# A change to a kernel

A Trainium2 kernel in raw Bass. Each change is traced through the code before it is run; then its result is given, and at the end why.

## The reference

~~~python
import numpy as np
import jax
import jax.numpy as jnp
def _softmax(x, axis=-1):
    return jax.nn.softmax(x, axis=axis)
def _gelu(x):
    return jax.nn.gelu(x, approximate=True)
def _silu(x):
    return jax.nn.silu(x)
def _sigmoid(x):
    return jax.nn.sigmoid(x)
def _layernorm(x, axis=-1, eps=1e-05):
    m = jnp.mean(x, axis=axis, keepdims=True)
    v = jnp.var(x, axis=axis, keepdims=True)
    return (x - m) / jnp.sqrt(v + eps)
def _scatter_add(tgt, idx, src, axis=0):
    return tgt.at[idx].add(src)
def _segment_sum(src, seg, n):
    return jax.ops.segment_sum(src, seg, n)
kernel_name = 'mk_adj_resnorm_d1_adj_r2_01b828'
def setup_inputs(seed: int=0):
    np.random.seed(seed)
    _w = jnp.asarray
    def _rec_inputs():
        import jax
        import jax.numpy as jnp
        _gk = jax.random.key(seed)
        x = -0.0005207 + 1.001 * jax.random.normal(jax.random.fold_in(_gk, 1), (8192, 128), jnp.float32)
        _a = jax.random.bernoulli(jax.random.fold_in(_gk, 2), 0.000488281, (8192, 8192))
        _a = jnp.logical_or(_a, jnp.eye(8192, dtype=bool))
        _af = _a.astype(jnp.float32)
        _af = _af * jax.random.uniform(jax.random.fold_in(_gk, 3), (8192, 8192), jnp.float32, 0.05, 1)
        adj = _af
        return (x, adj)
    x, adj = _rec_inputs()
    def _L0_gnn_setup():
        import jax, jax.numpy as jnp
        import numpy as np
        N, IN_C, OUT_C = (4096, 128, 128)
        key = jax.random.key(seed)
        k1, k2, k3 = jax.random.split(key, 3)
        x = jax.random.normal(k1, (N, IN_C), dtype=jnp.float32)
        adj = jax.random.uniform(k2, (N, N), dtype=jnp.float32)
        limit = float(np.sqrt(6.0 / (IN_C + OUT_C)))
        weight = jax.random.uniform(k3, (IN_C, OUT_C), dtype=jnp.float32, minval=-limit, maxval=limit)
        bias = jnp.zeros((OUT_C,), dtype=jnp.float32)
        return {'x': x, 'adj': adj, 'weight': weight, 'bias': bias}
    _L0_gnn_all = _L0_gnn_setup()
    _L0_gnn_in = {k: v for k, v in _L0_gnn_all.items() if k in ('weight', 'bias')}
    del _L0_gnn_all
    return {'x': x, 'adj': adj, 'L0_gnn_weight': _L0_gnn_in['weight'], 'L0_gnn_bias': _L0_gnn_in['bias']}
def reference(x, adj, L0_gnn_weight, L0_gnn_bias):
    import jax
    import jax.numpy as jnp
    def _L0_gnn_ref(x, adj, weight, bias):
        import jax, jax.numpy as jnp
        import numpy as np
        N, IN_C, OUT_C = (4096, 128, 128)
        deg = jnp.sum(adj, axis=1)
        d = deg ** (-0.5)
        d = jnp.where(jnp.isinf(d), 0.0, d)
        adj_norm = d[:, None] * adj * d[None, :]
        support = x @ weight
        out = adj_norm @ support + bias
        return out
    x = _layernorm(x + _L0_gnn_ref(x, adj, L0_gnn_weight, L0_gnn_bias), axis=-1)
    return x
_drawn_inputs = setup_inputs
def setup_inputs(seed=0):
    import zlib
    import numpy as np
    out = dict(_drawn_inputs(seed))
    spreads = {'L0_gnn_bias': (0.0, 0.1)}
    factors = {}
    for name, (base, spread) in spreads.items():
        noise = np.random.default_rng([zlib.crc32(name.encode()), seed]).standard_normal(out[name].shape)
        drawn = base * np.exp(spread * noise) if base else spread * noise
        out[name] = jnp.asarray(drawn.astype(out[name].dtype))
    for name, factor in factors.items():
        out[name] = (out[name] * factor).astype(out[name].dtype)
    return out
~~~

## The kernel

This version passes the check below.

~~~python
import concourse.bass as bass
from concourse import mybir
from contextlib import ExitStack
def normalized_adjacency_layernorm(nc, adj_t, x, x_t, weight, bias, parked, out):
    f32 = mybir.dt.float32
    f32r = mybir.dt.float32r
    ALU = mybir.AluOpType
    ACT = mybir.ActivationFunctionType
    P = 128
    N, C = x.shape
    TILE = adj_t.shape[-1]
    KB = TILE // P
    NT = N // TILE
    CELLS = KB * TILE
    EPS = 1e-5
    F32_MAX = 3.4028234e38
    BAND = 3
    RING = 6
    LEAD = 6
    PIECES = 2
    PK = KB // PIECES
    IN_FLIGHT = 3
    BANKS = 6
    SCALED_IN_SLOT = CELLS // (KB * C)
    PIECE_SLOTS = 2 * IN_FLIGHT // PIECES
    OWN, LENT_BY_SCALED = "own", "scaled"
    PLACES = [(0, NT - 1), (OWN, NT), (1, NT - 1), (2, NT - 1), (LENT_BY_SCALED, NT - SCALED_IN_SLOT)]
    assert len(PLACES) == BAND + 2 and PIECE_SLOTS == 3
    def finds_a_place(row, col):
        return col - row == BAND + 1 and col < PLACES[row % (BAND + 2)][1]
    def waiting_columns(row):
        return [j for j in range(NT - 1, row - 1, -1) if j - row <= BAND or finds_a_place(row, j)]
    def load_order(row):
        lead = min(LEAD, row)
        only_summed = [j for j in range(NT - 1, row, -1) if j not in waiting_columns(row)]
        waiting = waiting_columns(row)
        at_once = list(range(row - 1, -1, -1))
        return only_summed + at_once[:lead] + waiting + at_once[lead:]
    def at_once(row):
        return list(range(row - 1, -1, -1))
    def waited_for(col):
        return [i for i in range(col + 1) if col in waiting_columns(i)]
    def held_back(row):
        return 0 if row < 6 else 1 if row < 12 else 2
    FIRST_DONE = min(i for i in range(NT) if len(waiting_columns(i)) == NT - i)
    PARKED = FIRST_DONE
    TURNS = NT + PARKED
    def row_of(turn):
        return turn if turn < NT else NT + PARKED - 1 - turn
    def second_columns(turn):
        row = row_of(turn)
        return [j for j in range(row, NT) if j not in waiting_columns(row)]
    def is_split(turn, col):
        return turn >= NT or (col == NT - 1 and turn >= FIRST_DONE)
    products = []
    for i in range(NT):
        products += [(i, j) for j in at_once(i)]
        products += [(k, i) for k in waited_for(i)]
    for t in range(NT, TURNS):
        products += [(t, j) for j in second_columns(t)]
    plain_no = {p: n for n, p in enumerate([p for p in products if not is_split(*p)])}
    split_products = [p for p in products if is_split(*p)]
    split_no = {p: n for n, p in enumerate(split_products)}
    first_of = {t: [p for p in products if p[0] == t][0] for t in range(TURNS)}
    last_of = {t: [p for p in products if p[0] == t][-1] for t in range(TURNS)}
    band_slot = [RING + d * (d + 1) // 2 for d in range(BAND + 1)]
    FIRST_PLACE = RING + (BAND + 1) * (BAND + 2) // 2
    SLOTS = FIRST_PLACE + len(PLACES)
    factor_no = {j: n for n, j in enumerate(dict.fromkeys(j for _, j in split_products))}
    takes_first = {j: [p for p in split_products if p[1] == j][0] for j in factor_no}
    FACTORS = len(factor_no)
    FACTORS_IN_SLOT = CELLS // (2 * KB * C)
    ADDS = NT - 1 + 2
    def adds_through(row, position):
        return row * ADDS + max(position, 1)
    loads, slot_of, load_count = [], {}, {}
    uses, free_after, last_in_slot = [0] * SLOTS, [(0, 0, 0)] * SLOTS, [None] * SLOTS
    def load(turn, col, slot, adds):
        uses[slot] += 1
        loads.append((turn, col, slot, free_after[slot]))
        slot_of[turn, col], load_count[turn, col] = slot, uses[slot]
        free_after[slot] = (adds, plain_no.get((turn, col), -1) + 1, PIECES * (split_no.get((turn, col), -1) + 1))
        if turn < NT:
            last_in_slot[slot] = (turn, col)
    second_pass = [(t, j) for t in range(NT, TURNS) for j in second_columns(t)]
    second_slots = []
    passing = 0
    for t in range(NT):
        for pos, j in enumerate(load_order(t)):
            if finds_a_place(t, j):
                load(t, j, FIRST_PLACE + t % (BAND + 2), adds_through(t, pos))
            elif 0 <= j - t <= BAND:
                load(t, j, band_slot[j - t] + t % (j - t + 1), adds_through(t, pos))
            else:
                load(t, j, passing % RING, adds_through(t, pos))
                passing += 1
            if j == t:
                for dist in range(NT - t, BAND + 1):
                    second_slots.append(band_slot[dist] + (t - 1 - dist) % (dist + 1))
                    load(*second_pass[len(second_slots) - 1], second_slots[-1], 0)
    second_slots += [slot_of[k, NT - 1] for k in waited_for(NT - 1)]
    for n in range(BAND * (BAND + 1) // 2, len(second_pass)):
        load(*second_pass[n], second_slots[n % len(second_slots)], 0)
    WHOLE, TURN_BACK, RESIDUAL, SQUARES, VARIANCE, SHIFT, STORE = 1, 2, 3, 4, 5, 6, 7
    APART = 4
    last_steps_from = []
    for e in range(NT):
        done = split_no[last_of[FIRST_DONE + e]]
        last_steps_from.append(max(done, last_steps_from[-1] + APART) if e else done)
    def now(step, n):
        return [e for e in range(NT) if last_steps_from[e] + step == n]
    ROUNDS = last_steps_from[-1] + STORE + 1
    with ExitStack() as ctx:
        def sb(name, shape, dt=f32):
            return ctx.enter_context(nc.sbuf_tensor(name, shape, dt))
        def ps(name, shape):
            return ctx.enter_context(nc.psum_tensor(name, shape, f32))
        def sem(name):
            return ctx.enter_context(nc.semaphore(name))
        with nc.sbuf_tensor("scaled_as_tiles", [P, NT // SCALED_IN_SLOT, CELLS], f32) as scaled_as_tiles:
            pass
        scaled = sb("scaled", [P, NT * KB, C])
        sums = sb("sums", [P, CELLS])
        folded = sb("folded", [P, TILE])
        tiles_waiting = sb("tiles_waiting", [P, FIRST_PLACE - RING + 1, CELLS])
        with nc.sbuf_tensor("pieces_as_tiles", [P, PIECE_SLOTS, CELLS], f32) as pieces_as_tiles:
            pass
        tile_hi = sb("tile_hi", [P, IN_FLIGHT, PK * TILE], f32r)
        tile_lo = sb("tile_lo", [P, IN_FLIGHT, PK * TILE], f32r)
        park_out = sb("park_out", [P, TILE])
        xt_in = sb("xt_in", [P, TILE])
        w_in = sb("w_in", [P, C])
        ident = sb("ident", [P, P])
        ones = sb("ones", [P, 1])
        minus_half = sb("minus_half", [P, KB])
        zeros = sb("zeros", [P, KB])
        degree = sb("degree", [P, NT, KB])
        d = sb("d", [P, NT, KB])
        is_inf = sb("is_inf", [P, KB], mybir.dt.int32)
        z_sum = sb("z_sum", [P, 2, KB])
        minus_mean = sb("minus_mean", [P, 2, KB])
        square_sum = sb("square_sum", [P, 2, KB])
        variance = sb("variance", [P, 2, KB])
        rstd = sb("rstd", [P, 2, KB])
        shift = sb("shift", [P, 2, KB])
        z = sums[:, 0:2 * TILE].rearrange("p (b i c) -> p b i c", b=2, c=C)
        x_in = sums[:, 2 * TILE:4 * TILE].rearrange("p (b i c) -> p b i c", b=2, c=C)
        squares = folded.rearrange("p (i c) -> p i c", c=C)
        park_in = xt_in
        bias_in = w_in
        with nc.sbuf_tensor("tiles_passing", [P, RING, CELLS], f32) as tiles_passing:
            pass
        factors = sb("factors", [P, FACTORS, 2, KB, C], f32r)
        whole_t = sb("whole_t", [P, 2, TILE])
        def in_slot(slot):
            if slot < RING:
                return tiles_passing[:, slot, :]
            if slot < FIRST_PLACE:
                return tiles_waiting[:, slot - RING, :]
            place = PLACES[slot - FIRST_PLACE][0]
            if place == OWN:
                return tiles_waiting[:, FIRST_PLACE - RING, :]
            if place == LENT_BY_SCALED:
                return scaled_as_tiles[:, NT // SCALED_IN_SLOT - 1, :]
            return pieces_as_tiles[:, place, :]
        def tile(t, j):
            return in_slot(slot_of[t, j])
        acc = [ps(f"acc{b}", [P, TILE]) for b in range(BANKS)]
        turned = [ps(f"turned{b}", [P, KB, C]) for b in range(2)]
        xw_ps = turned[0]
        degree_ps = turned[1][:, 0, 0:2 * KB].rearrange("p (b k) -> p b k", b=2)
        tile_loaded = [sem(f"tile_loaded{s}") for s in range(SLOTS)]
        xt_loaded = sem("xt_loaded")
        x_loaded = [sem(f"x_loaded{b}") for b in range(2)]
        y_stored = [sem(f"y_stored{b}") for b in range(2)]
        park_stored = sem("park_stored")
        park_loaded = sem("park_loaded")
        weight_loaded = sem("weight_loaded")
        bias_loaded = sem("bias_loaded")
        consts_set = sem("consts_set")
        ident_cleared = sem("ident_cleared")
        ident_ready = sem("ident_ready")
        added = sem("added")
        multiplied = sem("multiplied")
        piece_multiplied = sem("piece_multiplied")
        hi_ready = sem("hi_ready")
        lo_ready = sem("lo_ready")
        factor_hi_ready = sem("factor_hi_ready")
        factor_lo_ready = sem("factor_lo_ready")
        xw_product = sem("xw_product")
        xw_saved = sem("xw_saved")
        degree_product = sem("degree_product")
        degree_saved = sem("degree_saved")
        powered = sem("powered")
        masked = sem("masked")
        d_ready = sem("d_ready")
        scaled_ready = sem("scaled_ready")
        park_ready = sem("park_ready")
        whole_ready = sem("whole_ready")
        turned_back = sem("turned_back")
        xb_ready = sem("xb_ready")
        z_ready = sem("z_ready")
        mean_ready = sem("mean_ready")
        squared = sem("squared")
        variance_ready = sem("variance_ready")
        rstd_ready = sem("rstd_ready")
        shift_ready = sem("shift_ready")
        y_ready = sem("y_ready")
        rows_of = x.rearrange("(t k p) c -> t p k c", k=KB, p=P)
        out_rows = out.rearrange("(t k p) c -> t p k c", k=KB, p=P)
        def wait_loaded(eng, t, j):
            eng.wait_ge(tile_loaded[slot_of[t, j]], 16 * load_count[t, j])
        def wait_product(eng, t, j):
            if is_split(t, j):
                eng.wait_ge(piece_multiplied, PIECES * (split_no[t, j] + 1))
            else:
                eng.wait_ge(multiplied, plain_no[t, j] + 1)
        def wait_factor_memory(eng, j):
            wait_product(eng, *last_in_slot[factor_no[j] // FACTORS_IN_SLOT])
        def brings_factor(t, j):
            return (t, j) == takes_first[j]
        block = ctx.enter_context(nc.Block())
        @block.sync
        def _(sp):
            sp.dma_start(w_in[:, :], weight[:, :]).then_inc(weight_loaded, 16)
            for n, (t, j, slot, (adds, plain, pieces)) in enumerate(loads):
                if t < NT and j == load_order(t)[0]:
                    if t >= 1:
                        sp.wait_ge(xw_product, t)
                    sp.dma_start(xt_in[:, :], x_t[:, t * TILE:(t + 1) * TILE]).then_inc(xt_loaded, 16)
                if adds:
                    sp.wait_ge(added, adds)
                if plain:
                    sp.wait_ge(multiplied, plain)
                if pieces:
                    sp.wait_ge(lo_ready, pieces)
                sp.dma_start(in_slot(slot), adj_t[row_of(t), j]).then_inc(tile_loaded[slot], 16)
        @block.vector
        def _(dve):
            nc.vector.memset(ones[:, :], 1.0)
            nc.vector.memset(minus_half[:, :], -0.5)
            nc.vector.memset(zeros[:, :], 0.0).then_inc(consts_set, 1)
            def degree_guard(i):
                dve.wait_ge(powered, i + 1)
                nc.vector.tensor_scalar(is_inf[:, :], d[:, i, :], F32_MAX, None, ALU.is_gt
                                        ).then_inc(masked, 1)
                dve.wait_ge(masked, i + 1)
                nc.vector.copy_predicated(d[:, i, :], is_inf[:, :], zeros[:, :]).then_inc(d_ready, 1)
            def rest_of_factor(j):
                dve.wait_ge(factor_hi_ready, factor_no[j] + 1)
                wait_factor_memory(dve, j)
                nc.vector.tensor_tensor(factors[:, factor_no[j], 1], scaled[:, j * KB:(j + 1) * KB, :],
                                        factors[:, factor_no[j], 0].bitcast(f32), ALU.subtract
                                        ).then_inc(factor_lo_ready, 1)
            def rest_of_piece(t, j, q):
                m = PIECES * split_no[t, j] + q
                dve.wait_ge(hi_ready, m + 1)
                wait_loaded(dve, t, j)
                if m >= IN_FLIGHT:
                    dve.wait_ge(piece_multiplied, m - IN_FLIGHT + 1)
                span = slice(q * PK * TILE, (q + 1) * PK * TILE)
                nc.vector.tensor_tensor(tile_lo[:, m % IN_FLIGHT, :], tile(t, j)[:, span],
                                        tile_hi[:, m % IN_FLIGHT, :].bitcast(f32), ALU.subtract
                                        ).then_inc(lo_ready, 1)
            for i in range(NT):
                order = load_order(i)
                for pos in range(1, NT):
                    for j in (order[0:2] if pos == 1 else order[pos:pos + 1]):
                        wait_loaded(dve, i, j)
                    before = tile(i, order[0]) if pos == 1 else sums[:, :]
                    if i + pos > 1:
                        dve.wait_ge(added, adds_through(i, pos) - 1)
                    nc.vector.tensor_tensor(sums[:, :], before, tile(i, order[pos]), ALU.add).then_inc(added, 1)
                    if pos == 1 and i >= 1:
                        degree_guard(i - 1)
                dve.wait_ge(added, (i + 1) * ADDS - 2)
                nc.vector.tensor_tensor(sums[:, 0:2 * TILE], sums[:, 0:2 * TILE], sums[:, 2 * TILE:4 * TILE],
                                        ALU.add).then_inc(added, 1)
                dve.wait_ge(added, (i + 1) * ADDS - 1)
                if i >= 1:
                    dve.wait_ge(degree_product, i)
                nc.vector.tensor_tensor(folded[:, :], sums[:, 0:TILE], sums[:, TILE:2 * TILE], ALU.add
                                        ).then_inc(added, 1)
            degree_guard(NT - 1)
            def whole(e):
                t = FIRST_DONE + e
                wait_product(dve, *last_of[t])
                if e >= 2:
                    dve.wait_ge(turned_back, e - 1)
                if t < NT:
                    nc.vector.tensor_copy(whole_t[:, e % 2, :], acc[t % BANKS][:, :]
                                          ).then_inc(whole_ready, 1)
                else:
                    dve.wait_ge(park_loaded, 16 * (t - NT + 1))
                    nc.vector.tensor_tensor(whole_t[:, e % 2, :], acc[t % BANKS][:, :], park_in[:, :], ALU.add
                                            ).then_inc(whole_ready, 1)
            def residual(e):
                b, r = e % 2, row_of(FIRST_DONE + e)
                dve.wait_ge(xb_ready, e + 1)
                dve.wait_ge(turned_back, e + 1)
                if e >= 2:
                    dve.wait_ge(y_stored[b], 16 * (e // 2))
                for k in range(KB):
                    nc.vector.scalar_tensor_tensor(z[:, b, k, :], turned[b][:, k, :], d[:, r, k:k + 1],
                                                   x_in[:, b, k, :], ALU.mult, ALU.add,
                                                   accum_out=z_sum[:, b, k:k + 1]).then_inc(z_ready, 1)
                dve.wait_ge(z_ready, KB * (e + 1))
                nc.vector.tensor_scalar(minus_mean[:, b, :], z_sum[:, b, :], -1.0 / C, None, ALU.mult
                                        ).then_inc(mean_ready, 1)
            def deviation(e):
                b = e % 2
                dve.wait_ge(squared, KB * (e + 1))
                nc.vector.tensor_scalar(variance[:, b, :], square_sum[:, b, :], 1.0 / C, EPS,
                                        ALU.mult, ALU.add).then_inc(variance_ready, 1)
            def mean_shift(e):
                b = e % 2
                dve.wait_ge(rstd_ready, e + 1)
                nc.vector.tensor_tensor(shift[:, b, :], minus_mean[:, b, :], rstd[:, b, :], ALU.mult
                                        ).then_inc(shift_ready, 1)
            for n in range(split_no[FIRST_DONE, NT - 1], ROUNDS):
                if n < len(split_products):
                    t, j = split_products[n]
                    if brings_factor(t, j):
                        rest_of_factor(j)
                    for q in range(PIECES):
                        rest_of_piece(t, j, q)
                for step, do in ((WHOLE, whole), (RESIDUAL, residual), (VARIANCE, deviation),
                                 (SHIFT, mean_shift)):
                    for e in now(step, n):
                        do(e)
        @block.gpsimd
        def _(pool):
            nc.gpsimd.memset(ident[:, :], 0.0).then_inc(ident_cleared, 1)
            pool.wait_ge(ident_cleared, 1)
            nc.gpsimd.affine_select(out=ident[:, :], in_=ident[:, :], compare_op=ALU.not_equal, fill=1.0,
                                    base=0, pattern=[[-1, P]], channel_multiplier=1).then_inc(ident_ready, 1)
            pool.wait_ge(consts_set, 1)
            for i in range(NT):
                pool.wait_ge(degree_saved, i + 1)
                nc.gpsimd.tensor_tensor(d[:, i, :], degree[:, i, :], minus_half[:, :], ALU.pow
                                        ).then_inc(powered, 1)
            pool.wait_ge(bias_loaded, 16)
            for e in range(NT):
                pool.wait_ge(x_loaded[e % 2], 16 * (e // 2 + 1))
                nc.gpsimd.tensor_tensor(x_in[:, e % 2], x_in[:, e % 2],
                                        bias_in[:, None, :].to_broadcast([P, KB, C]), ALU.add
                                        ).then_inc(xb_ready, 1)
                pool.wait_ge(variance_ready, e + 1)
                nc.gpsimd.tensor_tensor(rstd[:, e % 2, :], variance[:, e % 2, :], minus_half[:, :], ALU.pow
                                        ).then_inc(rstd_ready, 1)
        @block.scalar
        def _(act):
            def round_factor(j):
                wait_factor_memory(act, j)
                act.wait_ge(scaled_ready, KB * (j + 1))
                nc.scalar.activation(factors[:, factor_no[j], 0], scaled[:, j * KB:(j + 1) * KB, :], ACT.Copy
                                     ).then_inc(factor_hi_ready, 1)
            def round_piece(t, j, q):
                m = PIECES * split_no[t, j] + q
                wait_loaded(act, t, j)
                if m >= IN_FLIGHT:
                    act.wait_ge(piece_multiplied, m - IN_FLIGHT + 1)
                span = slice(q * PK * TILE, (q + 1) * PK * TILE)
                nc.scalar.activation(tile_hi[:, m % IN_FLIGHT, :], tile(t, j)[:, span], ACT.Copy
                                     ).then_inc(hi_ready, 1)
            def load_rows(e):
                act.dma_start(x_in[:, e % 2], rows_of[row_of(FIRST_DONE + e)]).then_inc(x_loaded[e % 2], 16)
            for i in range(NT):
                act.wait_ge(xw_product, i + 1)
                nc.scalar.activation(scaled[:, i * KB:(i + 1) * KB, :], xw_ps[:, :, :], ACT.Copy
                                     ).then_inc(xw_saved, 1)
                act.wait_ge(degree_product, i + 1)
                nc.scalar.activation(degree[:, i, :], degree_ps[:, i % 2, :], ACT.Copy).then_inc(degree_saved, 1)
                act.wait_ge(d_ready, i + 1)
                act.wait_ge(xw_saved, i + 1)
                for k in range(KB):
                    nc.scalar.activation(scaled[:, i * KB + k, :], scaled[:, i * KB + k, :], ACT.Copy,
                                         scale=d[:, i, k:k + 1]).then_inc(scaled_ready, 1)
                for r in range(FIRST_DONE):
                    if last_of[r] == (r, i):
                        wait_product(act, r, i)
                        if r > 0:
                            act.wait_ge(park_stored, 16 * r)
                        nc.scalar.activation(park_out[:, :], acc[r % BANKS][:, :], ACT.Copy
                                             ).then_inc(park_ready, 1)
                        act.wait_ge(park_ready, r + 1)
                        act.dma_start(parked[r], park_out[:, :]).then_inc(park_stored, 16)
            act.wait_ge(xw_product, NT)
            act.dma_start(bias_in[:, :], bias.rearrange("(a c) -> a c", a=1).to_broadcast([P, C])
                          ).then_inc(bias_loaded, 16)
            act.wait_ge(degree_product, NT)
            load_rows(0)
            load_rows(1)
            def load_parked(t):
                if t == NT:
                    act.wait_ge(park_stored, 16 * PARKED)
                else:
                    act.wait_ge(whole_ready, t - FIRST_DONE)
                act.dma_start(park_in[:, :], parked[row_of(t)]).then_inc(park_loaded, 16)
            def squares_of(e):
                b = e % 2
                act.wait_ge(mean_ready, e + 1)
                for k in range(KB):
                    nc.scalar.activation(squares[:, k, :], z[:, b, k, :], ACT.Square,
                                         bias=minus_mean[:, b, k:k + 1],
                                         accum_out=square_sum[:, b, k:k + 1]).then_inc(squared, 1)
                if e + 2 < NT:
                    load_rows(e + 2)
            def store(e):
                b = e % 2
                act.wait_ge(squared, KB * (e + 1))
                act.wait_ge(shift_ready, e + 1)
                for k in range(KB):
                    nc.scalar.activation(z[:, b, k, :], z[:, b, k, :], ACT.Identity,
                                         bias=shift[:, b, k:k + 1], scale=rstd[:, b, k:k + 1]
                                         ).then_inc(y_ready, 1)
                act.wait_ge(y_ready, KB * (e + 1))
                act.dma_start(out_rows[row_of(FIRST_DONE + e)], z[:, b]).then_inc(y_stored[b], 16)
            load_parked(NT)
            for n in range(split_no[FIRST_DONE, NT - 1], ROUNDS):
                if n < len(split_products):
                    t, j = split_products[n]
                    if brings_factor(t, j):
                        round_factor(j)
                    for q in range(PIECES):
                        round_piece(t, j, q)
                for e in now(SQUARES, n):
                    squares_of(e)
                for e in now(STORE, n):
                    store(e)
                for e in now(WHOLE + 1, n):
                    if NT - FIRST_DONE <= e < NT - 1:
                        load_parked(FIRST_DONE + e + 1)
            for b in range(2):
                act.wait_ge(y_stored[b], 16 * (NT // 2))
        @block.tensor
        def _(pe):
            def xw(i):
                pe.wait_ge(xt_loaded, 16 * (i + 1))
                if i == 0:
                    pe.wait_ge(weight_loaded, 16)
                if i >= 1:
                    pe.wait_ge(xw_saved, i)
                for k in range(KB):
                    last = nc.tensor.matmul(xw_ps[:, k, :], xt_in[:, k * P:(k + 1) * P],
                                            w_in[:, :], start=True, stop=True)
                last.then_inc(xw_product, 1)
            def degrees(i):
                pe.wait_ge(added, (i + 1) * ADDS)
                if i == 0:
                    pe.wait_ge(consts_set, 1)
                if i >= 2:
                    pe.wait_ge(degree_saved, i - 1)
                for m in range(KB):
                    last = nc.tensor.matmul(degree_ps[:, i % 2, m:m + 1], folded[:, m * P:(m + 1) * P],
                                            ones[:, :], start=True, stop=True)
                last.then_inc(degree_product, 1)
            def multiply(t, j):
                first, last = (t, j) == first_of[t], (t, j) == last_of[t]
                if first and t >= BANKS:
                    before = t - BANKS
                    if before < FIRST_DONE:
                        pe.wait_ge(park_ready, before + 1)
                    else:
                        pe.wait_ge(whole_ready, before - FIRST_DONE + 1)
                if is_split(t, j):
                    multiply_split(t, j, first, last)
                    return
                wait_loaded(pe, t, j)
                pe.wait_ge(scaled_ready, KB * (j + 1))
                for k in range(KB):
                    mm = nc.tensor.matmul(acc[t % BANKS][:, :], scaled[:, j * KB + k, :],
                                          tile(t, j)[:, k * TILE:(k + 1) * TILE],
                                          start=(first and k == 0), stop=(last and k == KB - 1))
                mm.then_inc(multiplied, 1)
            def multiply_split(t, j, first, last):
                pe.wait_ge(factor_lo_ready, factor_no[j] + 1)
                bank = acc[t % BANKS][:, :]
                for q in range(PIECES):
                    m = PIECES * split_no[t, j] + q
                    pe.wait_ge(hi_ready, m + 1)
                    for k in range(PK):
                        hi, lo = (factors[:, factor_no[j], part, q * PK + k, :] for part in (0, 1))
                        moving = tile_hi[:, m % IN_FLIGHT, k * TILE:(k + 1) * TILE]
                        nc.tensor.matmul(bank, lo, moving, start=(first and q == 0 and k == 0), stop=False)
                        nc.tensor.matmul(bank, hi, moving, start=False, stop=False)
                    pe.wait_ge(lo_ready, m + 1)
                    for k in range(PK):
                        mm = nc.tensor.matmul(bank, factors[:, factor_no[j], 0, q * PK + k, :],
                                              tile_lo[:, m % IN_FLIGHT, k * TILE:(k + 1) * TILE],
                                              start=False, stop=(last and q == PIECES - 1 and k == PK - 1))
                    mm.then_inc(piece_multiplied, 1)
            def turn_back(e):
                pe.wait_ge(whole_ready, e + 1)
                if e >= 2:
                    pe.wait_ge(z_ready, KB * (e - 1))
                else:
                    pe.wait_ge(xw_saved, NT)
                if e == 0:
                    pe.wait_ge(ident_ready, 1)
                for k in range(KB):
                    last = nc.tensor.transpose(turned[e % 2][:, k, :], whole_t[:, e % 2, k * P:(k + 1) * P],
                                               ident[:, :])
                last.then_inc(turned_back, 1)
            for i in range(NT):
                xw(i)
                early = len(at_once(i)) - held_back(i)
                for j in at_once(i)[:early]:
                    multiply(i, j)
                degrees(i)
                for j in at_once(i)[early:]:
                    multiply(i, j)
                if i < NT - 1:
                    for k in waited_for(i):
                        multiply(k, i)
            for n in range(split_no[FIRST_DONE, NT - 1], ROUNDS):
                if n < len(split_products):
                    multiply(*split_products[n])
                for e in now(TURN_BACK, n):
                    turn_back(e)
def kernel(x, adj, L0_gnn_weight, L0_gnn_bias):
    import numpy as np
    import concourse.bacc as bacc
    from concourse import mybir
    from concourse.bass_utils import run_bass_kernel_spmd
    tile, part = 512, 128
    n, c = x.shape
    nt, kb = n // tile, tile // part
    adj = np.asarray(adj)
    x = np.ascontiguousarray(x)
    adj_t = np.ascontiguousarray(
        adj.reshape(nt, tile, nt, kb, part).transpose(0, 2, 4, 3, 1)).reshape(nt, nt, part, kb * tile)
    arrays = {
        "adj_t": adj_t, "x": x, "x_t": np.ascontiguousarray(x.T),
        "weight": np.ascontiguousarray(L0_gnn_weight), "bias": np.ascontiguousarray(L0_gnn_bias),
    }
    nc = bacc.Bacc("TRN2", target_bir_lowering=False, num_devices=1)
    aps = {name: nc.dram_tensor(name, a.shape, mybir.dt.from_np(a.dtype), kind="ExternalInput").ap()
           for name, a in arrays.items()}
    aps["adj_t"] = aps["adj_t"].rearrange("i j p (k r) -> i j p k r", k=kb)
    parked = nc.dram_tensor("parked", (nt, part, tile), mybir.dt.float32, kind="Internal").ap()
    out = nc.dram_tensor("out", (n, c), mybir.dt.float32, kind="ExternalOutput").ap()
    normalized_adjacency_layernorm(nc, aps["adj_t"], aps["x"], aps["x_t"], aps["weight"], aps["bias"], parked, out)
    result = run_bass_kernel_spmd(nc, [arrays], core_ids=[0])
    return result.results[0]["out"]
~~~

## The check

Each version is built for the chip and then run in the instruction-level simulator with its race detector on. The run must end, and the outputs must be finite and agree with the reference within bounds. A version can fail by a data race, a semaphore race, a deadlock, NaN or inf, wrong values, a read of memory that it has not written, or a refusal by the build. The simulator fills memory that was never written with NaN and refuses most reads of bytes that still belong to an earlier tile.

## Change 1, to the kernel above

~~~diff
--- before.py
+++ after.py
@@ -101,7 +101,7 @@
     second_slots += [slot_of[k, NT - 1] for k in waited_for(NT - 1)]
     for n in range(BAND * (BAND + 1) // 2, len(second_pass)):
         load(*second_pass[n], second_slots[n % len(second_slots)], 0)
-    WHOLE, TURN_BACK, RESIDUAL, SQUARES, VARIANCE, SHIFT, STORE = 1, 2, 3, 4, 5, 6, 7
+    WHOLE, TURN_BACK, RESIDUAL, SQUARES, VARIANCE, SHIFT, STORE = 1, 2, 4, 6, 8, 9, 10
     APART = 4
     last_steps_from = []
     for e in range(NT):
~~~

### Trace

**Step 1. The diff.** One hunk changes the round offsets. WHOLE=1 and TURN_BACK=2 stay. RESIDUAL goes 3→4, SQUARES 4→6, VARIANCE 5→8, SHIFT 6→9, STORE 7→10. This moves `residual`, `deviation`, `mean_shift` (VectorE) and `squares_of`, `store` (ScalarE) between rounds and lengthens `ROUNDS`. It touches `z`, `x_in`, `turned`, the statistics buffers, and the semaphores `xb_ready`, `variance_ready`, `rstd_ready`, `y_stored`, `x_loaded`, `z_ready`. `APART = 4` and the GpSimd loop are unchanged.

**Step 2. Constants.** TILE=512, KB=4, NT=16. Row 11 finds a place for column 15 (11 % 5 = 1, limit 16), so FIRST_DONE=11. Split products 0..4 are (11,15)..(15,15). The second pass adds 1,3,3,4,5,6,7,8,9,10,11 products, 72 in all. `done` is 0,1,2,3,4,5,8,11,15,20,26,33,41,50,60,71. `last_steps_from` is 0,4,8,...,52 for e=0..13, then 60 and 71. `ROUNDS` = 71+10+1 = 82, so `store(15)` at round 81 is still emitted.

**Step 3. New rounds.**
- e=0: whole 1, turn_back 2, residual 4, squares 6, deviation 8, shift 9, store 10.
- e=1: whole 5, turn_back 6, residual 8, squares 10, deviation 12.
- e=2: whole 9, turn_back 10, residual 12.

Round 8 now holds both `residual(1)` and `deviation(0)` on VectorE. With the old offsets `deviation(0)` stood at round 5 and `residual(1)` at round 7.

**Step 4. Is a double buffer reused too early?** `residual(2)` at round 12 overwrites `z[:, 0]` after `dve.wait_ge(y_stored[b], 16 * (e // 2))`, and `store(0)` is issued at round 10, so that wait can be met. `turn_back(2)` waits `z_ready >= KB * (e - 1)` = 4, given by `residual(0)` at round 4. `load_rows(2)` in `squares_of(0)` overwrites `x_in[:, 0]` after `act.wait_ge(mean_ready, 1)`. The `mean_ready` increment follows `z_ready >= 4`, so the reads of `x_in[:, 0]` are complete. All three reuses are guarded by explicit waits.

**Step 5. Can `x_loaded[0]` be met by the wrong increment?** GpSimd waits for 16, then raises `xb_ready` to 1. That leads through `residual(0)` to `mean_ready`, and only then is the second DMA on `x_loaded[0]` issued. The first wait is ordered before the second increment.

**Step 6. PSUM up to round 8.** `residual(0)` reads `turned[0]` after `turned_back >= 1`. `turn_back(1)` writes `turned[1]`, a separate tensor of 4 × 128 fp32 = 2 KiB per partition. The handover of the `acc` banks depends on WHOLE, which the diff leaves alone. No new pair of accesses meets in one bank.

**Step 7. Can round 8 on VectorE finish?** The order inside a round is `((WHOLE, whole), (RESIDUAL, residual), (VARIANCE, deviation), (SHIFT, mean_shift))`. So `residual(1)` is emitted before `deviation(0)`. `residual(1)` opens with `dve.wait_ge(xb_ready, e + 1)`, which needs 2.

The only increment of `xb_ready` is in the GpSimd loop. Each trip runs the bias add `.then_inc(xb_ready, 1)`, then `pool.wait_ge(variance_ready, e + 1)`, then the `rstd` power. Trip e=0 brings `xb_ready` to 1 and stops at `variance_ready >= 1`. The second increment lies in trip e=1, behind that wait.

The only increment of `variance_ready` is in `deviation`, and `deviation(0)` stands behind `residual(1)` on VectorE. The Trainium skill, page "PSUM — Partial Sum Buffer", states that the VectorE and GpSimd queues are strict FIFO, so neither engine can pass its wait. VectorE needs `xb_ready` = 2 and holds 1. GpSimd needs `variance_ready` = 1 and holds 0. The cycle is closed and does not depend on timing.

**Step 8. What the other engines do meanwhile.** VectorE issues `rest_of_piece` for round 8 before the stall, so `lo_ready` ends at 18. TensorE finishes piece m=17, starts m=18 and stops at `lo_ready >= 19`. ScalarE rounds m=18, 19, 20, which need `piece_multiplied` 16, 17, 18. It stops at m=21 in round 10, which needs 19. Each of these `tile_hi` writes sits behind its unchanged wait. The SP queue stops at a `lo_ready` wait. Nothing unguarded runs in this tail.

**Step 9. Middle and last trips.** The same collision would repeat for every pair four rounds apart. For example, `residual(7)` and `deviation(6)` both fall in round 32. For e=14 and 15 the gaps are wider: `deviation(13)` at 60 precedes `residual(14)` at 64, and `deviation(14)` at 68 precedes `residual(15)` at 75. Those would clear, but they are never reached.

**Step 10. Forecast.** No allocation, shape or operand changes, so a refusal for space or operands is not expected. The accesses before round 8 are ordered by the waits quoted in steps 4 to 6. The first fault met is the cycle in step 7, certain on every schedule: `dve.wait_ge(xb_ready, 2)` against `pool.wait_ge(variance_ready, 1)`. The run should hang in round 8, before any output row is stored.

Verdict before the run: it deadlocks (chance of passing: 2 in 100).

### Result

The version deadlocked.

~~~text
DeadlockException: Deadlock detected!
simulate(): machine quiescent with 42 timeline(s) still parked — deadlock:
  core 0 I-1862: parked on SemWait { wait: SyncWait { sync_type: semaphore, id: 151, ant_name: Some("xb_ready"), wait_mode: sem_ge_imm, wait_value: Some(2), wait_reg: None }, receive_overhead_ns: 11 }
  core 0 I-2684: parked on SemWait { wait: SyncWait { sync_type: semaphore, id: 155, ant_name: Some("variance_ready"), wait_mode: sem_ge_imm, wait_value: Some(1), wait_reg: None }, receive_overhead_ns: 35 }
  core 0 I-3045: parked on SemWait { wait: SyncWait { sync_type: semaphore, id: 135, ant_name: Some("piece_multiplied"), wait_mode: sem_ge_imm, wait_value: Some(19), wait_reg: None }, receive_overhead_ns: 8 }
[cut]
~~~

## Trying a fix

Step 7 found it: `xb_ready` wait value 2 is `residual(1)`, `variance_ready` value 1 is GpSimd's first trip; `piece_multiplied` 19 is step 8's ScalarE stop. The rest is cut. With GpSimd's loop as it stands, the repair must emit `deviation(0)` before `residual(1)`; reordering VectorE's tuple keeps every new offset.

~~~diff
--- before.py
+++ after.py
@@ -325,5 +325,5 @@
                     for q in range(PIECES):
                         rest_of_piece(t, j, q)
-                for step, do in ((WHOLE, whole), (RESIDUAL, residual), (VARIANCE, deviation),
+                for step, do in ((WHOLE, whole), (VARIANCE, deviation), (RESIDUAL, residual),
                                  (SHIFT, mean_shift)):
                     for e in now(step, n):
~~~

In round 8 `deviation(0)` needs only `squared` 4 from round 6; it frees GpSimd to raise `xb_ready` to 2 for `residual(1)`. The new risk lies in round 10, where `squares_of(1)` now precedes `store(0)` and overwrites `squares`. Its `mean_ready` wait follows `residual(1)`, hence the `squared` wait of `deviation(0)`, so the writes are ordered. `residual(2)` in round 12 still finds `store(0)` issued. A pass is expected. Chance of passing: 93 in 100.

The patched version passed the check.

The pass confirms that the cycle is gone and that the later shared rounds finish; the patched version was not run on a chip. The patch cures the fault and keeps all five moved offsets. It takes no freedom away: with GpSimd's loop as it stands, `residual(e+1)` can never pass its `xb_ready` wait before `deviation(e)` has run. The cycle could also be broken in the GpSimd loop, by hoisting the next bias add above its `variance_ready` wait. With RESIDUAL still listed first, the `mean_ready` wait of `squares_of(1)` would then no longer follow the `squared` wait of `deviation(0)`, so the argument above for the writes to `squares` would no longer serve; no run tested that.

## Why change 1 failed

The rule comes from the code: with GpSimd's loop as it stands, `deviation(e)` must be emitted before `residual(e+1)`. With RESIDUAL listed first, rows `APART` rounds apart need VARIANCE < RESIDUAL + APART. The kernel above had 5 < 7; the change gives 8 < 8, false. Listing VARIANCE first makes equality enough.

With the strict FIFO queues of step 7, a chip would hang too (not run).

The trace in hindsight. Step 7 decided it: it read the order inside round 8 as well as the round numbers, and so named the two waits that the message names first.

The result agrees with step 8's ScalarE stop, and the printed message reports no race or refusal. The TensorE and SP stops of step 8 are not in its printed part. The collisions of step 9 were never reached in the failing version; the patched version ran through those rounds with VARIANCE listed first.

To carry over. When round offsets of a hand-scheduled pipeline move, list each engine's emitted order for two neighbouring rows, including the order inside one round. Check it against any engine whose loop keeps a fixed per-row order, here GpSimd's increment for row e+1 behind its wait on row e.
